# A change to a kernel

A Trainium2 kernel in raw Bass. Each change is traced through the code before it is run; then its result is given, and at the end why.

## The inputs

The reference program's inputs, by name, type and shape:

~~~text
x: float32 [4096, 128]
adj: int32 [4096, 4096]
L0_gnn_W: float32 [128, 128]
L0_gnn_a: float32 [256, 1]
L0_ffn_ln1_w: float32 [128]
L0_ffn_ln2_w: float32 [128]
L0_ffn_wq: float32 [128, 128]
L0_ffn_wk: float32 [64, 128]
L0_ffn_wv: float32 [64, 128]
L0_ffn_wo: float32 [128, 128]
L0_ffn_router_w: float32 [8, 128]
L0_ffn_w1: float32 [8, 341, 128]
L0_ffn_w2: float32 [8, 128, 341]
L0_ffn_w3: float32 [8, 341, 128]
L1_gnn_W_w: float32 [128, 128]
L1_gnn_W_b: float32 [128]
L1_gnn_a: float32 [256, 1]
L1_ffn_router_w1: float32 [128, 64]
L1_ffn_router_b1: float32 [64]
L1_ffn_router_w2: float32 [64, 6]
L1_ffn_router_b2: float32 [6]
L1_ffn_expert_w1: float32 [6, 128, 128]
L1_ffn_expert_b1: float32 [6, 128]
L1_ffn_expert_w2: float32 [6, 128, 128]
L1_ffn_expert_b2: float32 [6, 128]
L1_ffn_expert_w3: float32 [6, 128, 128]
L1_ffn_expert_b3: float32 [6, 128]
L2_gnn_W: float32 [128, 128]
L2_gnn_b: float32 [128]
L2_gnn_a: float32 [128, 1]
L2_ffn_Wg: float32 [128, 8]
L2_ffn_bg: float32 [8]
L2_ffn_bias: float32 [8]
L2_ffn_W1: float32 [8, 128, 256]
L2_ffn_b1: float32 [8, 256]
L2_ffn_W2: float32 [8, 256, 128]
L2_ffn_b2: float32 [8, 128]
L3_gnn_W: float32 [128, 128]
L3_gnn_b_W: float32 [128]
L3_gnn_a_vec: float32 [256]
L3_gnn_b_a: float32 [1]
L3_ffn_Wg: float32 [128, 8]
L3_ffn_bg: float32 [8]
L3_ffn_W1: float32 [8, 128, 256]
L3_ffn_b1: float32 [8, 256]
L3_ffn_W2: float32 [8, 256, 128]
L3_ffn_b2: float32 [8, 128]
~~~

## The kernel

This version passes the check below. Parts that the changes do not touch are left out, as marked.

~~~python
from contextlib import ExitStack, contextmanager
import numpy as np
import concourse.bass as bass
from concourse import mybir
ALU = mybir.AluOpType
ACT = mybir.ActivationFunctionType
AX = mybir.AxisListType
F32 = mybir.dt.float32
BF16 = mybir.dt.bfloat16
U8 = mybir.dt.uint8
I32 = mybir.dt.int32
RMAX = bass.bass_isa.ReduceOp.max
P = 128
N = 4096
D = 128
T = N // P
G = 4
NG = T // G
GW = G * P
IC = 1024
NI = N // IC
NB = IC // P
# ... lines 23 to 28 stand in the diff
    def __init__(self, tensor, width):
        self.tensor, self.width, self.used = tensor, width, 0
    def cut(self, shape, dt=F32, align=1):
        size = {F32: 4, I32: 4, BF16: 2, U8: 1}[dt]
        n = int(np.prod(shape[1:]))
        columns = -(-n * size // 4)
        start = -(-self.used // align) * align
        assert start + columns <= self.width, (shape, start, self.width)
        self.used = start + columns
        flat = self.tensor[0:shape[0], start:start + columns]
        if dt != F32:
            flat = flat.bitcast(dt)[:, 0:n]
        names = [f"d{i}" for i in range(len(shape) - 1)]
        if len(names) > 1:
            flat = flat.rearrange(f"p ({' '.join(names)}) -> p {' '.join(names)}", **dict(zip(names, shape[1:])))
        return flat
@contextmanager
def stage(k):
    marks, before = (k.work.used, k.banks.used), k.nc.snapshot_sems()
    yield
    k.work.used, k.banks.used = marks
# ... lines 50 to 56 left out
def is_later(count):
    return not isinstance(count, int) or count > 0
# ... lines 59 to 62 left out
class LayerNorm:
    def __init__(self, k, name):
        self.k = k
        self.mean2, self.diff, self.m2, self.std = (k.work.cut([P, T]) for _ in range(4))
        self.step_done, self.var_ready, self.std_ready = (
            k.nc.alloc_semaphore(f"{name}_ln_{n}") for n in ("step_done", "var_ready", "std_ready"))
    def vector_part(self, dve):
# ... lines 70 to 73 left out
        nc.vector.tensor_tensor(diff[:], even_mean, odd_mean, ALU.subtract).then_inc(step_done, 1)
        dve.wait_ge(step_done, 1)
        nc.vector.scalar_tensor_tensor(out=diff[:], in0=diff[:], scalar=0.25, in1=diff[:],
                                       op0=ALU.mult, op1=ALU.mult).then_inc(step_done, 1)
        dve.wait_ge(step_done, 2)
        nc.vector.scalar_tensor_tensor(out=k.var[:], in0=m2[:], scalar=1.0 / D, in1=diff[:],
                                       op0=ALU.mult, op1=ALU.add).then_inc(step_done, 1)
# ... lines 81 to 85 left out
        nc.vector.scalar_tensor_tensor(out=k.shift[:], in0=mean2[:], scalar=-0.5, in1=k.rstd[:],
                                       op0=ALU.mult, op1=ALU.mult).then_inc(step_done, 1)
# ... lines 88 to 91 left out
def gnn_layer(k, name, kind, load_adj=False):
    nc, d = k.nc, k.dram
    with stage(k), ExitStack() as ctx:
        sb = lambda shape, dt=F32: k.work.cut(shape, dt)
        t = {
            "V": sb([P, T, VW]),
            "a_row": sb([P, N]) if kind != "tanh" else None,
# ... lines 99 to 104 stand in the diff
def gnn_project(k, name, kind, t):
    nc, x = k.nc, k.x
    V, a_row, b_col, b_exp = t["V"], t["a_row"], t["b_col"], t["b_exp"]
    tanh = kind == "tanh"
    bias = k.dram.get(f"{name}_b_row")
    with stage(k), ExitStack() as ctx:
# ... lines 111 to 117 stand in the diff
        b_row, b_wide, bc = sb([P, D]), sb([P, P]), sb([P, 1])
        ba = sb([P, 1])
        aw_row = sb([P, D])
        const2 = sb([P, 2])
        xn = [sb([P, G, D]) for u in range(2)]
        xT = [sb([P, GW]) for u in range(2)]
# ... lines 124 to 135 stand in the diff
        v_done, v_taken, a_taken = sem("v_done"), sem("v_taken"), sem("a_taken")
        h_ready, h_tanh, h_summed, h_scaled, h_taken = (
# ... lines 138 to 148 stand in the diff
            loads += [(WT[:], dr[f"{name}_WT"]), (a2[:], dr[f"{name}_a2"])]
        if bias is not None:
            loads += [(b_row[:], bias.partition_broadcast(P))]
            if not tanh:
                loads += [(bc[:], dr[f"{name}_b_col"])]
        has_ba = f"{name}_ba" in dr
        if has_ba:
            loads += [(ba[:], dr[f"{name}_ba"].partition_broadcast(P))]
        @block.sync
        def _(sp):
            for out, src in loads:
                sp.dma_start(out, src).then_inc(weights_in, 16)
        @block.gpsimd
        def _(pool):
            nc.gpsimd.memset(V[:, :, D:VW], 1.0).then_inc(ones_set, 1)
            pool.wait_ge(top_ready, 1)
            nc.gpsimd.partition_all_reduce(b_all[:], b_top[:], P, RMAX).then_inc(top_all, 1)
        @block.tensor
        def _(pe):
            def transposes(g, u):
                pe.wait_ge(xn_ready, g + 1)
                if is_later(g - 1):
                    pe.wait_ge(xT_ready, g - 1)
                for j in range(G):
                    last = nc.tensor.transpose(xT_ps[u][:, j * P:(j + 1) * P], xn[u][:, j, :], k.ident[:])
                last.then_inc(tr_done, 1)
            def project(g, u):
                pe.wait_ge(xT_ready, g + 1)
# ... lines 177 to 189 stand in the diff
                transposes(u, u)
            pe.wait_ge(weights_in, 16 * len(loads))
            if not tanh:
                nc.tensor.matmul(wa_ps, WT[:], a2[:], start=True, stop=True).then_inc(wa_done, 1)
                if bias is not None:
                    pe.wait_ge(wide_ready, 1)
                    nc.tensor.matmul(c_ps, b_wide[:], a2[:], start=True, stop=True).then_inc(wa_done, 1)
                pe.wait_ge(wa_ready, 1)
# ... lines 198 to 201 left out
                project(u, u)
            with pe.Fori(1, NG // 2 - 1) as i:
                for u in range(2):
                    transposes(i * 2 + (2 + u), u)
                for u in range(2):
                    project(i * 2 + u, u)
            for u in range(2):
# ... lines 209 to 214 stand in the diff
            def copy_T(g, u):
                act.wait_ge(tr_done, g + 1)
                if is_later(g - 1):
                    act.wait_ge(v_done, g - 1)
                nc.scalar.activation(xT[u][:], xT_ps[u][:], ACT.Copy).then_inc(xT_ready, 1)
            def take(g, u):
                if tanh:
                    act.wait_ge(h_ready, g + 1)
                    nc.scalar.activation(h[u][:], h[u][:], ACT.Tanh).then_inc(h_tanh, 1)
                else:
                    act.wait_ge(v_done, g + 1)
                    nc.scalar.activation(a_row[:, bass.ds(g * GW, GW)], a_ps[u][:], ACT.Identity,
                                         bias=const2[:, 0:1]).then_inc(a_taken, 1)
            ln.scalar_part(act)
            for u in range(2):
                copy_T(u, u)
            for u in range(2):
                copy_T(2 + u, u)
            if not tanh:
                act.wait_ge(const_ready, 1)
            for u in range(2):
                take(u, u)
            with act.Fori(1, NG // 2 - 1) as i:
                for u in range(2):
                    copy_T(i * 2 + (2 + u), u)
                for u in range(2):
                    take(i * 2 + u, u)
# ... lines 242 to 248 stand in the diff
            def link(ins):
                links[0] += 1
                ins.then_inc(chain, 1)
                dve.wait_ge(chain, links[0])
            def normalise(g, u):
                if is_later(g - 1):
                    dve.wait_ge(tr_done, g - 1)
                for j in range(G):
                    at = bass.ds(g * G + j, 1)
                    last = nc.vector.tensor_scalar(xn[u][:, j:j + 1, :], x[:, at, :], k.rstd[:, at], k.shift[:, at],
                                                   ALU.mult, ALU.add)
                last.then_inc(xn_ready, 1)
            def take(g, u):
                dve.wait_ge(v_done, g + 1)
                at = bass.ds(g * G, G)
# ... lines 264 to 277 stand in the diff
                nc.vector.tensor_reduce(h_sum[:, at], h[u][:], AX.X, ALU.add).then_inc(h_summed, 1)
                dve.wait_ge(h_summed, g + 1)
                nc.vector.tensor_tensor(h[u][:], h[u][:], aw_row[:, None, :].to_broadcast([P, G, D]),
                                        ALU.mult).then_inc(h_scaled, 1)
                dve.wait_ge(h_scaled, g + 1)
                nc.vector.tensor_reduce(b_col[:, at], h[u][:], AX.X, ALU.add).then_inc(h_taken, 1)
# ... lines 284 to 295 stand in the diff
                        link(nc.vector.tensor_copy(const2[:], c_ps))
                        nc.vector.tensor_tensor(const2[:, 0:1], const2[:, 0:1], ba[:], ALU.add).then_inc(const_ready, 1)
                    else:
                        nc.vector.tensor_copy(const2[:], c_ps).then_inc(const_ready, 1)
                else:
                    nc.vector.memset(const2[:], 0.0).then_inc(const_ready, 1)
            for u in range(2):
# ... lines 303 to 305 left out
            if tanh:
                for u in range(2):
                    reduce_h(u, u)
            with dve.Fori(1, NG // 2 - 1) as i:
# ... lines 310 to 313 left out
                if tanh:
                    for u in range(2):
                        reduce_h(i * 2 + u, u)
            for u in range(2):
                take(NG - 2 + u, u)
            if tanh:
                for u in range(2):
# ... lines 321 to 349 stand in the diff
    tanh, elu = kind == "tanh", kind == "elu"
    STEPS = 4
    RING = 4
# ... lines 353 to 365 stand in the diff
        mask_ready, act_passed = sem("mask_ready"), sem("act_passed")
        block = ctx.enter_context(nc.Block())
        if load_adj:
            @block.sync
            def _(sp):
                def load(s, jt, ic, u):
                    if is_later(s - (RING - 1)):
                        sp.wait_ge(mask_ready, s - (RING - 1))
                    sp.dma_start(adj[u][:], k.dram["adjT"][bass.ds(jt * P, P), bass.ds(ic * IC, IC)]).then_inc(adj_in[u], 16)
                for u in range(RING):
                    load(u, u, 0, u)
                with sp.Fori(1, T // RING) as i:
                    for u in range(RING):
                        load(i * RING + u, i * RING + u, 0, u)
                with sp.Fori(1, NI) as ic:
                    with sp.Fori(0, T // RING) as i:
                        for u in range(RING):
                            load(ic * T + i * RING + u, i * RING + u, ic, u)
        @block.scalar
        def _(act):
            def exps(ic, i, u):
# ... lines 387 to 399 stand in the diff
                    nc.scalar.activation(low[:], low[:], ACT.Exp).then_inc(low_exp, 1)
            if tanh:
                take(0)
                with act.Fori(1, NI) as ic:
                    take(ic)
            else:
                for u in range(STEPS):
                    exps(0, 0, u)
                with act.Fori(1, T // STEPS) as i:
                    for u in range(STEPS):
                        exps(0, i, u)
                with act.Fori(1, NI) as ic:
# ... lines 412 to 421 left out
                    with act.Fori(2, T // STEPS) as i:
# ... lines 423 to 427 left out
        def _(dve):
            def weights(ic, i, u):
                cols = bass.ds(ic * IC, IC)
                if load_adj:
                    for v in (u, u + 1):
                        dve.wait_ge(adj_in[v], (ic * (T // RING) + i) * 16 + 16)
                        nc.vector.tensor_scalar(mask[:, bass.ds(i * STEPS + v, 1), cols], adj[v][:, None, :], 0.0, None,
                                                ALU.is_gt).then_inc(mask_ready, 1)
                for v in (u, u + 1):
                    s, at = ic * T + i * STEPS + v, bass.ds(i * STEPS + v, 1)
                    if load_adj:
                        dve.wait_ge(mask_ready, s + 1)
                    if is_later(s - 1):
                        dve.wait_ge(p_used, s - 1)
                    if tanh:
                        nc.vector.tensor_copy(p[v % 2][:, None, :], mask[:, at, cols]).then_inc(p_ready, 1)
                    else:
                        dve.wait_ge(e_ready, s + 1)
                        nc.vector.scalar_tensor_tensor(out=p[v % 2][:, None, :], in0=e[v % 2][:, None, :],
                                                       scalar=b_exp[:, at], in1=mask[:, at, cols],
                                                       op0=ALU.max, op1=ALU.mult).then_inc(p_ready, 1)
            def link(n, ins):
# ... lines 450 to 457 stand in the diff
                    link(links + 1, nc.vector.tensor_scalar(lone[:], num[:, :, D], 0.0, None, ALU.is_equal))
                    link(links + 2, nc.vector.scalar_tensor_tensor(out=den[:], in0=lone[:], scalar=float(N), in1=num[:, :, D],
                                                                   op0=ALU.mult, op1=ALU.add))
                    for b in range(NB):
                        nc.vector.scalar_tensor_tensor(out=num[:, b, 0:D], in0=all_sum[:], scalar=lone[:, b:b + 1],
                                                       in1=num[:, b, 0:D], op0=ALU.mult, op1=ALU.add)
                    link(links + 3, nc.vector.reciprocal(inv[:], den[:]))
            def finish_quotients(ic, links):
                before = links + (2 if tanh else 3)
                link(before + 1, nc.vector.tensor_tensor(num[:, :, 0:D], num[:, :, 0:D],
                                                         inv[:, :, None].to_broadcast([P, NB, D]), ALU.mult))
                if elu:
                    nc.vector.tensor_scalar(low[:], num[:, :, 0:D], 0.0, None, ALU.min).then_inc(low_ready, 1)
                    link(before + 2, nc.vector.tensor_scalar(num[:, :, 0:D], num[:, :, 0:D], 0.0, -1.0, ALU.max, ALU.add))
            def finish_x(ic, links):
                tiles = bass.ds(ic * NB, NB)
                if elu:
                    dve.wait_ge(low_exp, ic + 1)
                    link(links + 6, nc.vector.tensor_tensor(num[:, :, 0:D], num[:, :, 0:D], low[:], ALU.add))
                nc.vector.tensor_tensor(x[:, tiles, :], x[:, tiles, :], num[:, :, 0:D], ALU.add).then_inc(x_added, 1)
                dve.wait_ge(x_added, ic + 1)
                for b in range(NB):
                    tile_stats(k, bass.ds(ic * NB + b, 1))
            n_links = 3 if tanh else 6 if elu else 4
            for u in range(0, STEPS, 2):
                weights(0, 0, u)
            with dve.Fori(1, T // STEPS) as i:
                for u in range(0, STEPS, 2):
                    weights(0, i, u)
            with dve.Fori(1, NI) as ic:
# ... lines 488 to 495 left out
                with dve.Fori(2, T // STEPS) as i:
                    for u in range(0, STEPS, 2):
                        weights(ic, i, u)
            last = NI - 1, (NI - 1) * n_links
            finish_denominators(*last)
            finish_quotients(*last)
            finish_x(*last)
        @block.tensor
        def _(pe):
# ... lines 505 to 518 stand in the diff
                    step(ic, i, 0)
                    step(ic, i, 1)
                step(ic, T // 2 - 1, 0)
                step(ic, T // 2 - 1, 1, last=True)
            chunk(0)
            with pe.Fori(1, NI) as ic:
                chunk(ic)
def ffn_spec(s):
    return {
        0: dict(E=8, hidden=[128, 128, 85], kind="gated", router="softmax_norm"),
        1: dict(E=6, hidden=[128], kind="deep", router="softmax_twice"),
        2: dict(E=8, hidden=[128, 128], kind="relu", router="softmax"),
        3: dict(E=8, hidden=[128, 128], kind="gelu", router="mask"),
    }[s]
def ffn_layer(k, s):
    nc, name, spec = k.nc, f"L{s}f", ffn_spec(s)
    with stage(k), ExitStack() as ctx:
        sb = lambda shape, dt=F32: k.work.cut(shape, dt)
        t = {"xT": sb([P, N]), "logits": sb([P, T, spec["E"]]),
# ... lines 538 to 541 left out
def ffn_transpose(k, name, spec, t, src=None):
    nc, x, E = k.nc, k.x if src is None else src, spec["E"]
    deep, gated = spec["kind"] == "deep", spec["kind"] == "gated"
    RH = D // 2
    with stage(k), ExitStack() as ctx:
        sb = lambda shape, dt=F32: k.work.cut(shape, dt)
        sem = lambda n: nc.alloc_semaphore(f"{name}_t_{n}")
        ps = lambda shape: k.banks.cut(shape, align=512)
# ... lines 550 to 557 left out
        xT_ps = [ps([P, GW]) for u in range(2)]
        rh_ps = [ps([RH, GW]) for u in range(2)] if deep else None
        lg_ps = ps([P, 512])
# ... lines 561 to 565 left out
        dr = k.dram
        loads = [(r_w[:], dr[f"{name}_r_w"])]
        loads += [(ln2[:], dr[f"{name}_ln2"])] if gated else [(r_b[:], dr[f"{name}_r_b"].partition_broadcast(P))]
        if deep:
            loads += [(r_w1[:], dr[f"{name}_r_w1"]), (r_b1[:], dr[f"{name}_r_b1"])]
# ... lines 571 to 577 left out
        def _(dve):
# ... lines 579 to 586 left out
            def keep(g, u):
                dve.wait_ge(xs_ready, g + 1)
                nc.vector.tensor_copy(t["xT"][:, bass.ds(g * GW, GW)], xs[u][:]).then_inc(xT_ready, 1)
# ... lines 590 to 601 left out
            dve.wait_ge(weights_in, 16 * len(loads))
# ... lines 603 to 611 left out
        def _(act):
            def copy_T(g, u):
# ... lines 614 to 617 left out
                nc.scalar.activation(xs[u][:], xT_ps[u][:], ACT.Copy, scale=ln2[:] if gated else 1.0).then_inc(xs_ready, 1)
# ... lines 619 to 625 left out
            act.wait_ge(weights_in, 16 * len(loads))
# ... lines 627 to 643 left out
        def _(pe):
# ... lines 645 to 672 left out
            pe.wait_ge(weights_in, 16 * len(loads))
# ... lines 674 to 683 left out
def ffn_route(k, name, spec, t):
    nc, E, router = k.nc, spec["E"], spec["router"]
    logits, gates = t["logits"], t["gates"]
    with stage(k), ExitStack() as ctx:
        sb = lambda shape, dt=F32: k.work.cut(shape, dt)
        sem = lambda n: nc.alloc_semaphore(f"{name}_r_{n}")
        first = sb([P, E])
# ... lines 691 to 700 left out
        def _(act):
            if softmax:
                act.wait_ge(to_exp, 1)
                nc.scalar.activation(score[:], score[:], ACT.Exp).then_inc(exp_done, 1)
            if router in ("softmax", "softmax_twice"):
                act.wait_ge(to_exp, 2 if softmax else 1)
                nc.scalar.activation(two[:], two[:], ACT.Exp).then_inc(exp_done, 1)
        @block.vector
        def _(dve):
            links = [0]
            def link(ins):
                links[0] += 1
                ins.then_inc(chain, 1)
                dve.wait_ge(chain, links[0])
# ... lines 715 to 720 left out
            if softmax:
                reduce(top[0][:], logits[:], ALU.max)
                nc.vector.tensor_tensor(score[:], logits[:], wide(top[0]), ALU.subtract).then_inc(to_exp, 1)
# ... lines 724 to 746 left out
            elif router != "mask":
                nc.vector.tensor_tensor(two[:], top[1][:], top[0][:], ALU.subtract).then_inc(to_exp, 1)
# ... lines 749 to 756 left out
def ffn_experts(k, name, spec, t):
    nc, x, E, kind, hidden = k.nc, k.x, spec["E"], spec["kind"], spec["hidden"]
    xT, gates = t["xT"], t["gates"]
# ... lines 760 to 766 left out
    with stage(k), ExitStack() as ctx:
        sb = lambda shape, dt=F32: k.work.cut(shape, dt)
        sem = lambda n: nc.alloc_semaphore(f"{name}_e_{n}")
        ps = lambda shape: k.banks.cut(shape, align=512)
# ... lines 771 to 787 left out
        dr = k.dram
        loads = [(w_in[:], dr[f"{name}_w_in"]), (w_out[:], dr[f"{name}_w_out"])]
# ... lines 790 to 800 left out
        def _(pe):
            def first_product(c, n):
                e, m = units[n]
                lo, w = sum(hidden[:m]), hidden[m]
# ... lines 805 to 839 left out
            pe.wait_ge(weights_in, 16 * len(loads))
# ... lines 841 to 851 left out
        def _(act):
# ... lines 853 to 875 left out
            act.wait_ge(weights_in, 16 * len(loads))
# ... lines 877 to 891 left out
        def _(dve):
            def product(c, n):
# ... lines 894 to 897 left out
                nc.vector.tensor_tensor(hid[u][0:w, :], act_out[n % 2][0:w, :], up_ps[u][0:w, :], ALU.mult).then_inc(hid_ready, 1)
            n_chain = 2 if bias else 1
            def add(c, e):
                done = (c * E + e) * n_chain
                dve.wait_ge(out_done, (c * E + e) * M + M + HS)
                for b in range(G):
                    at = bass.ds(c * G + b, 1)
                    ins = nc.vector.scalar_tensor_tensor(out=x[:, at, :], in0=y_ps[e % 2][:, b:b + 1, :], scalar=gates[:, at, e:e + 1],
# ... lines 906 to 908 left out
                if bias:
                    for b in range(G):
                        at = bass.ds(c * G + b, 1)
                        ins = nc.vector.scalar_tensor_tensor(out=x[:, at, :], in0=b_out[:, e:e + 1, :], scalar=gates[:, at, e:e + 1],
# ... lines 913 to 920 left out
            dve.wait_ge(weights_in, 16 * len(loads))
            with dve.Fori(0, NG) as c:
# ... lines 923 to 932 left out
                for b in range(G):
                    tile_stats(k, bass.ds(c * G + b, 1))
def ffn0_layer(k):
    nc, name, spec = k.nc, "L0f", ffn_spec(0)
    with stage(k), ExitStack() as ctx:
        sb = lambda shape, dt=F32: k.work.cut(shape, dt)
        dram_r = nc.dram_tensor("r_scratch", (N, D), F32, kind="Internal").ap()
        causal_attention(k, dram_r)
        t = {"xT": sb([P, N]), "logits": sb([P, T, spec["E"]]),
# ... lines 942 to 948 left out
def rms_norm_scale(k, r, dram_r):
    nc = k.nc
    with stage(k), ExitStack() as ctx:
        sem = lambda n: nc.alloc_semaphore(f"rms_{n}")
        square = [k.work.cut([P, G, D]) for u in range(2)]
# ... lines 954 to 971 left out
        def _(dve):
            nc.vector.memset(k.shift[:], 0.0)
            for g in range(NG):
                dve.wait_ge(squared, g + 1)
                nc.vector.tensor_reduce(k.rstd[:, g * G:(g + 1) * G], square[g % 2][:], AX.X, ALU.add).then_inc(reduced, 1)
            dve.wait_ge(reduced, NG)
            nc.vector.tensor_scalar(k.rstd[:], k.rstd[:], 1.0 / D, 1e-6, ALU.mult, ALU.add).then_inc(sum_ready, 1)
            dve.wait_ge(root_ready, 1)
# ... lines 980 to 986 stand in the diff
                "v": k.work.cut([P, T, NKV, HV])}
        q_parts = k.nc.dram_tensor("q_parts", (PARTS, P, N), BF16, kind="Internal").ap()
        k_parts = k.nc.dram_tensor("k_parts", (PARTS, NKV * HD, N), BF16, kind="Internal").ap()
        attention_project(k, kept, q_parts, k_parts)
        attention_attend(k, kept, q_parts, dram_r)
def attention_project(k, kept, q_parts, k_parts):
    nc, x, d, ka, kb, v = k.nc, k.x, k.dram, kept["ka"], kept["kb"], kept["v"]
    scale = 1.0 / float(np.sqrt(np.float32(HD)))
    with stage(k), ExitStack() as ctx:
        sb = lambda shape, dt=F32: k.work.cut(shape, dt)
        sem = lambda n: nc.alloc_semaphore(f"ap_{n}")
        ps = lambda shape: k.banks.cut(shape, align=512)
# ... lines 999 to 1008 left out
        parts = [sb([P, PARTS, GW], BF16), sb([KW, PARTS, GW], BF16)]
        xT_ps = [ps([P, GW]) for u in range(2)]
        ln = LayerNorm(k, "ap")
        f_ps = [ps([P, 2, GW]), ps([P, 2, GW])]
        v_ps = [ps([P, GW]) for u in range(2)]
        weights_in = sem("weights_in")
        tables_in = [sem(f"tables_in{u}") for u in range(2)]
        scaled, rms_ready, ones_set, chain = sem("scaled"), sem("rms_ready"), sem("ones_set"), sem("chain")
        xn_ready, tr_done, xs_ready = sem("xn_ready"), sem("tr_done"), sem("xs_ready")
        f_done, v_done, v_taken = sem("f_done"), sem("v_done"), sem("v_taken")
        rotated, high_ready, rest_ready, mid_ready, parts_ready = (
            sem(n) for n in ("rotated", "high_ready", "rest_ready", "mid_ready", "parts_ready"))
        parts_out, parts_in = [sem("q_out"), sem("k_out")], sem("parts_in")
        block = ctx.enter_context(nc.Block())
        loads = [(w_q[:], d["at_w_q"]), (w_qr[:], d["at_w_qr"]), (w_k[:], d["at_w_k"]), (w_kr[:], d["at_w_kr"]),
                 (w_v[:], d["at_w_v"]), (ln1[:], d["at_ln1"])]
        def tables(sp, c):
            cols = slice(c * GW, (c + 1) * GW)
# ... lines 1027 to 1031 left out
        def _(sp):
            for out, src in loads:
# ... lines 1034 to 1036 left out
            for c in range(NG):
                cols = slice(c * GW, (c + 1) * GW)
# ... lines 1039 to 1059 left out
        def _(pe):
            pe.wait_ge(weights_in, 16 * len(loads))
            for c in range(NG + 1):
# ... lines 1063 to 1069 left out
                if c:
                    last, xT = c - 1, xs[(c - 1) % 2]
                    pe.wait_ge(xs_ready, c)
                    for n, (w, width) in enumerate((((w_q, w_qr), P), ((w_k, w_kr), KW))):
# ... lines 1074 to 1076 left out
                        nc.tensor.matmul(f_ps[n][0:width, 1, :], w[1][:], xT[:], start=True, stop=True).then_inc(f_done, 1)
                    if last >= 2:
                        pe.wait_ge(v_taken, last - 1)
# ... lines 1080 to 1084 left out
        def _(act):
# ... lines 1086 to 1088 left out
            act.wait_ge(weights_in, 16 * len(loads))
            for c in range(NG + 1):
                if c < NG:
# ... lines 1092 to 1094 left out
                    nc.scalar.activation(xs[c % 2][:], xT_ps[c % 2][:], ACT.Copy, scale=ln1[:]).then_inc(xs_ready, 1)
                if c:
                    last = c - 1
                    for n in range(2):
# ... lines 1099 to 1101 left out
                        nc.scalar.activation(parts[n][:, 0, :], full[n][:], ACT.Copy).then_inc(high_ready, 1)
                    for n in range(2):
                        act.wait_ge(rest_ready, 2 * last + n + 1)
                        nc.scalar.activation(parts[n][:, 1, :], rest[n][:], ACT.Copy).then_inc(mid_ready, 1)
        @block.vector
        def _(dve):
            links = [0]
            def link(ins):
                links[0] += 1
                ins.then_inc(chain, 1)
                dve.wait_ge(chain, links[0])
# ... lines 1113 to 1121 left out
            for c in range(NG + 1):
# ... lines 1123 to 1130 left out
                if c:
# ... lines 1132 to 1135 left out
                    for n, (w, mul) in enumerate(((P, scale), (KW, 1.0))):
# ... lines 1137 to 1139 left out
                        nc.vector.scalar_tensor_tensor(out=rest[n][:], in0=f_ps[n][0:w, 1, :], scalar=mul,
                                                       in1=sin[last % 2][0:w, :], op0=ALU.mult, op1=ALU.mult).then_inc(rotated, 1)
                        dve.wait_ge(rotated, 4 * last + 2 * n + 1)
                        nc.vector.tensor_tensor(full[n][:], full[n][:], rest[n][:], ALU.add).then_inc(rotated, 1)
                    for n in range(2):
                        dve.wait_ge(high_ready, 2 * last + n + 1)
                        dve.wait_ge(rotated, 4 * last + 2 * n + 2)
                        nc.vector.tensor_tensor(rest[n][:], full[n][:], parts[n][:, 0, :], ALU.subtract).then_inc(rest_ready, 1)
                    dve.wait_ge(v_done, last + 1)
                    nc.vector.tensor_copy(v[:, last * G:(last + 1) * G, :, 0:HD],
                                          v_ps[last % 2][:, 0:G * KW].rearrange("p (t h e) -> p t h e", t=G, e=HD)).then_inc(v_taken, 1)
                    for n in range(2):
                        dve.wait_ge(rest_ready, 2 * last + n + 1)
                        dve.wait_ge(mid_ready, 2 * last + n + 1)
                        nc.vector.tensor_tensor(parts[n][:, 2, :], rest[n][:], parts[n][:, 1, :], ALU.subtract).then_inc(parts_ready, 1)
def attention_attend(k, kept, q_parts, dram_r):
    nc, x, d, ka, kb, v = k.nc, k.x, k.dram, kept["ka"], kept["kb"], kept["v"]
    with stage(k), ExitStack() as ctx:
        sb = lambda shape, dt=F32: k.work.cut(shape, dt)
        sem = lambda n: nc.alloc_semaphore(f"at_{n}")
        ps = lambda shape: k.banks.cut(shape, align=512)
        SCANS, UNITS = G * NH, G * NKV
# ... lines 1162 to 1174 left out
        s_ps = [ps([P, 2, GW]) for u in range(2)]
        acc = ps([P, NKV, GW])
# ... lines 1177 to 1182 left out
        s_done, p_ready, p_used, chain = sem("s_done"), sem("p_ready"), sem("p_used"), sem("chain")
# ... lines 1184 to 1188 left out
        loads = [(w_o[:], d["at_w_o"]), (tri[:], d["at_tri"]), (triT[:], d["at_triT"])]
# ... lines 1190 to 1221 left out
        def _(pool):
            nc.gpsimd.memset(zeros, 0.0).then_inc(constants_ready, 1)
            def copy_values(c, sc):
                for j in range(G):
                    at = units_before(c) + sc * UNITS + j * NKV
                    if is_later(at - UNITS + NKV):
                        pool.wait_ge(p_used, at - UNITS + NKV)
                    nc.gpsimd.tensor_copy(v_now[:, j, :, :], v[:, bass.ds(sc * G + j, 1), :, :]).then_inc(v_copied, 1)
# ... lines 1230 to 1235 left out
        def _(pe):
            def scan(c, sc, n, diagonal=False):
                b, head = n // NH, n % NH
                at, width = scans_before(c) + sc * SCANS + n, (b + 1) * P if diagonal else GW
# ... lines 1240 to 1247 left out
            def scores(c, sc, n, diagonal=False):
                j, kv = n // NKV, n % NKV
                at, lo = units_before(c) + sc * UNITS + n, j * P if diagonal else 0
# ... lines 1251 to 1259 left out
            def values(c, sc, n, diagonal=False):
# ... lines 1261 to 1264 left out
                lo = j * P if diagonal else 0
                for h in range(2):
                    ins = nc.tensor.matmul(acc[64 * h:64 * h + HV, kv, lo:GW], v_now[:, j, kv, :],
                                           p[kv][:, h, lo:GW], start=False, stop=diagonal and j == G - 1,
                                           skip_group_check=True)
                ins.then_inc(p_used, 1)
# ... lines 1271 to 1284 left out
            nc.tensor.transpose(s_ps[0][0:G * NH, 1, 0:P], top[:], k.ident[:]).then_inc(top_done, 1)
            for c in range(NG):
                if c:
                    pe.wait_ge(sums_copied, NKV * c)
                for kv in range(NKV):
                    nc.tensor.matmul(acc[:, kv, :], zeros, constants[:].rearrange("p n t -> p (n t)"), start=True, stop=False,
                                     skip_group_check=True)
# ... lines 1292 to 1316 left out
                if c + 1 < NG:
                    pe.wait_ge(top_ready, c + 2)
                    nc.tensor.transpose(s_ps[0][0:G * NH, 1, 0:P], top[:], k.ident[:]).then_inc(top_done, 1)
# ... lines 1320 to 1325 left out
        def _(act):
            def exps(c, sc, n, diagonal=False):
                j, kv = n // NKV, n % NKV
                at, lo = units_before(c) + sc * UNITS + n, j * P if diagonal else 0
                act.wait_ge(s_done, at + 1)
                if is_later(at - 1):
                    act.wait_ge(p_used, at - 1)
                nc.scalar.activation(p[kv][:, :, lo:GW], s_ps[kv][:, :, lo:GW], ACT.Exp).then_inc(p_ready, 1)
            def copy_top(c):
# ... lines 1335 to 1337 left out
                nc.scalar.activation(top_row[:], s_ps[0][0:G * NH, 1, 0:P], ACT.Copy, scale=-1.0).then_inc(top_copied, 1)
            act.wait_ge(weights_in, 16 * len(loads))
            nc.scalar.activation(ident16, k.ident[:], ACT.Copy).then_inc(constants_ready, 1)
            nc.scalar.activation(tri16, tri[:], ACT.Copy).then_inc(constants_ready, 1)
            nc.scalar.activation(triT16, triT[:], ACT.Copy).then_inc(constants_ready, 1)
            copy_top(0)
            for c in range(NG):
# ... lines 1345 to 1350 left out
                act.wait_ge(p_used, units_before(c + 1))
                for kv in range(NKV):
                    nc.scalar.activation(sums[kv][:], acc[:, kv, :], ACT.Copy).then_inc(sums_copied, 1)
                act.wait_ge(y_tr_done, c + 1)
                nc.scalar.activation(yT[:], s_ps[0][:, 0, :], ACT.Copy).then_inc(yT_ready, 1)
# ... lines 1356 to 1358 left out
        def _(dve):
            links = [0]
            def link(ins):
                links[0] += 1
                ins.then_inc(chain, 1)
                dve.wait_ge(chain, links[0])
            def greatest(c, sc, n, diagonal=False):
                b, head = n // NH, n % NH
                dve.wait_ge(scan_done, scans_before(c) + sc * SCANS + n + 1)
                nc.vector.tensor_reduce(tops[:, b, head, bass.ds(sc, 1)], scan_ps[n % 2][:, 0:(b + 1) * P if diagonal else GW],
                                        AX.X, ALU.max).then_inc(scan_taken, 1)
            def greatest_of_all(c):
# ... lines 1371 to 1373 left out
                nc.vector.tensor_reduce(top[:].rearrange("p (h b) -> p b h", h=NH), tops[:], AX.X, ALU.max).then_inc(top_ready, 1)
# ... lines 1375 to 1379 left out
            for c in range(NG):
# ... lines 1381 to 1388 left out
                for n in range(SCANS):
                    if n == 2:
# ... lines 1391 to 1394 left out
                        for kv in range(NKV):
                            for h in range(2):
                                ins = nc.vector.tensor_tensor(y[:, :, kv * 2 + h, :], sums_q[kv][:, h, :, 0:HD],
# ... lines 1398 to 1416 left out
def load_all(k):
    nc, parts = k.nc, 4
    with stage(k), ExitStack() as ctx:
# ... lines 1420 to 1422 left out
        tiles = T // parts
# ... lines 1424 to 1448 left out
def program(nc, dram, out, first=0, last=8):
    with ExitStack() as ctx:
        k = Kernel(nc, dram)
        k.out = out
        sb = lambda n, shape, dt=F32: ctx.enter_context(nc.sbuf_tensor(n, shape, dt))
# ... lines 1454 to 1459 left out
        k.banks = Workspace(ctx.enter_context(nc.psum_tensor("banks", [P, BANKS * 512], F32)), BANKS * 512)
# ... lines 1461 to 1471 left out
def lay_out(w):
    c = np.ascontiguousarray
    a = {"x": w["x"], "adjT": c(w["adj"].T), "ident": np.eye(P, dtype=np.float32)}
    for n, W, vec in ((0, w["L0_gnn_W"], w["L0_gnn_a"]), (1, w["L1_gnn_W_w"], w["L1_gnn_a"]),
                      (3, w["L3_gnn_W"].T, w["L3_gnn_a_vec"])):
# ... lines 1477 to 1486 left out
    def outward(W):
        e, h, d = W.shape
        tiles = -(-h // P)
# ... lines 1490 to 1498 left out
    for n, W in (("q", w["L0_ffn_wq"]), ("k", w["L0_ffn_wk"])):
# ... lines 1500 to 1522 left out
def kernel(**inputs):
# ... lines 1524 to 1527 left out
    for name, a in lay_out({n: np.asarray(v) for n, v in inputs.items()}).items():
        arrays[f"in_{name}_dram"] = a
        dram[name] = nc.dram_tensor(f"in_{name}_dram", a.shape, mybir.dt.from_np(a.dtype), kind="ExternalInput").ap()
# ... lines 1531 to 1533 left out
~~~

## The check

Each version is built for the chip and then run in the instruction-level simulator with its race detector on. The run must end, and the outputs must be finite and agree with the reference within bounds. A version can fail by a data race, a semaphore race, a deadlock, NaN or inf, wrong values, a read of memory that it has not written, or a refusal by the build. The simulator fills memory that was never written with NaN and refuses most reads of bytes that still belong to an earlier tile.

## Change 1, to the kernel above

~~~diff
--- before.py
+++ after.py
@@ -23,6 +23,7 @@
 VW = D + 1
 ROW_MAX = 70.0
 EPS = 1e-5
+PARTS = 3
 WORK = 19638
 BANKS = 8
 class Workspace:
@@ -99,6 +100,7 @@
             "b_col": sb([P, T]),
             "b_exp": sb([P, T]),
             "all_sum": sb([P, D]),
+            "V_parts": sb([P, T, PARTS, VW], BF16) if kind == "tanh" else None,
         }
         gnn_project(k, name, kind, t)
         gnn_attend(k, name, kind, t, load_adj)
@@ -111,7 +113,8 @@
         sb = lambda shape, dt=F32: k.work.cut(shape, dt)
         sem = lambda n: nc.alloc_semaphore(f"{name}_{n}")
         ps = lambda shape: k.banks.cut(shape, align=512)
-        W, WT = sb([P, D]), sb([P, D])
+        W_b, WT = sb([P, VW]), sb([P, D])
+        W = W_b[:, 0:D]
         a2 = sb([P, 2])
         wa = sb([P, 2])
         wa_wide = sb([P, P])
@@ -124,12 +127,13 @@
         h = [sb([P, G, D]) for u in range(2)] if tanh else None
         h_sum = sb([P, T]) if tanh else None
         b_top, b_all = sb([P, 1]), sb([P, 1])
-        v_sum = sb([P, D])
+        v_sum, v_part = sb([P, D]), sb([P, NG, D])
+        limit = sb([P, 1])
         xT_ps = [ps([P, GW]) for u in range(2)]
-        v_ps = [ps([P, G, D]) for u in range(2)]
+        v_ps = [ps([P, G, 256]) for u in range(2)]
         a_ps = [ps([P, GW]) for u in range(2)]
-        s_ps = ps([P, 512])
-        b_ps, wa_ps, c_ps, sum_ps = s_ps[:, 0:T], s_ps[:, 64:66], s_ps[:, 68:70], s_ps[:, 128:128 + D]
+        s_ps = a_ps[1]
+        wa_ps, c_ps, sum_ps = s_ps[:, 64:66], s_ps[:, 68:70], s_ps[:, 128:128 + D]
         weights_in, ones_set = sem("weights_in"), sem("ones_set")
         wa_done, wa_ready, const_ready, wide_ready = (sem(n) for n in ("wa_done", "wa_ready", "const_ready", "wide_ready"))
         xn_ready, tr_done, xT_ready = sem("xn_ready"), sem("tr_done"), sem("xT_ready")
@@ -138,11 +142,15 @@
             sem(n) for n in ("h_ready", "h_tanh", "h_summed", "h_scaled", "h_taken"))
         chain, top_ready, top_all, shifted, exp_ready = (
             sem(n) for n in ("chain", "top_ready", "top_all", "shifted", "exp_ready"))
+        b_taken, v_summed = sem("b_taken"), sem("v_summed")
+        weight_ready, high_ready, v_scaled, rest_ready, mid_ready = (
+            sem(n) for n in ("weight_ready", "high_ready", "v_scaled", "rest_ready", "mid_ready"))
+        V_parts, SPLITS = t["V_parts"], 4
         vsum_ready, sum_done = sem("vsum_ready"), sem("sum_done")
         block = ctx.enter_context(nc.Block())
         ln = LayerNorm(k, name)
         dr = k.dram
-        loads = [(W[:], dr[f"{name}_W"])]
+        loads = [(W, dr[f"{name}_W"])]
         if tanh:
             loads += [(aw_row[:], dr[f"{name}_a_row"].partition_broadcast(P))]
         else:
@@ -177,13 +185,14 @@
                 if is_later(g - 1):
                     pe.wait_ge(v_taken, g - 1)
                     if not tanh:
+                        pe.wait_ge(b_taken, g - 1)
+                width = D if tanh else VW
+                for j in range(G):
+                    last = nc.tensor.matmul(v_ps[u][:, j, 0:width], xT[u][:, j * P:(j + 1) * P], W_b[:, 0:width],
+                                            start=True, stop=True)
+                if not tanh:
+                    if is_later(g - 1):
                         pe.wait_ge(a_taken, g - 1)
-                for j in range(G):
-                    block_T = xT[u][:, j * P:(j + 1) * P]
-                    last = nc.tensor.matmul(v_ps[u][:, j, :], block_T, W[:], start=True, stop=True)
-                    if not tanh:
-                        nc.tensor.matmul(b_ps[:, bass.ds(g * G + j, 1)], block_T, wa[:, 1:2], start=True, stop=True)
-                if not tanh:
                     last = nc.tensor.matmul(a_ps[u][:], wa_wide[:], xT[u][:], start=True, stop=True)
                 last.then_inc(v_done, 1)
             for u in range(2):
@@ -209,6 +218,7 @@
                 project(NG - 2 + u, u)
             if not tanh:
                 pe.wait_ge(vsum_ready, 1)
+                pe.wait_ge(a_taken, NG)
                 nc.tensor.matmul(sum_ps, k.ones[:], v_sum[:], start=True, stop=True).then_inc(sum_done, 1)
         @block.scalar
         def _(act):
@@ -242,7 +252,20 @@
             for u in range(2):
                 take(NG - 2 + u, u)
             act.wait_ge(shifted, 1)
-            nc.scalar.activation(b_exp[:], b_col[:], ACT.Exp, scale=1.0 if tanh else 0.2).then_inc(exp_ready, 1)
+            nc.scalar.activation(b_exp[:], b_exp[:], ACT.Exp, scale=1.0 if tanh else 0.2).then_inc(exp_ready, 1)
+            if tanh:
+                act.wait_ge(weight_ready, 1)
+                act.wait_ge(ones_set, 1)
+                act.wait_ge(v_taken, NG)
+                for n in range(SPLITS + 1):
+                    if n < SPLITS:
+                        for at in range(n * T // SPLITS, (n + 1) * T // SPLITS):
+                            ins = nc.scalar.activation(V_parts[:, at, 0, :], V[:, at, :], ACT.Copy, scale=b_exp[:, at:at + 1])
+                        ins.then_inc(high_ready, 1)
+                    if n:
+                        tiles = slice((n - 1) * T // SPLITS, n * T // SPLITS)
+                        act.wait_ge(rest_ready, n)
+                        nc.scalar.activation(V_parts[:, tiles, 1, :], V[:, tiles, :], ACT.Copy).then_inc(mid_ready, 1)
         @block.vector
         def _(dve):
             links = [0]
@@ -264,14 +287,19 @@
                 if tanh:
                     if is_later(g - 1):
                         dve.wait_ge(h_taken, g - 1)
-                    nc.vector.tensor_tensor(h[u][:], v_ps[u][:], b_row[:, None, :].to_broadcast([P, G, D]),
+                    nc.vector.tensor_tensor(h[u][:], v_ps[u][:, :, 0:D], b_row[:, None, :].to_broadcast([P, G, D]),
                                             ALU.add).then_inc(h_ready, 1)
-                    nc.vector.tensor_copy(V[:, at, 0:D], v_ps[u][:]).then_inc(v_taken, 1)
+                    nc.vector.tensor_copy(V[:, at, 0:D], v_ps[u][:, :, 0:D]).then_inc(v_taken, 1)
                 elif bias is not None:
-                    nc.vector.tensor_tensor(V[:, at, 0:D], v_ps[u][:], b_row[:, None, :].to_broadcast([P, G, D]),
+                    nc.vector.tensor_tensor(V[:, at, 0:D], v_ps[u][:, :, 0:D], b_row[:, None, :].to_broadcast([P, G, D]),
                                             ALU.add).then_inc(v_taken, 1)
                 else:
-                    nc.vector.tensor_copy(V[:, at, 0:D], v_ps[u][:]).then_inc(v_taken, 1)
+                    nc.vector.tensor_copy(V[:, at, 0:D], v_ps[u][:, :, 0:D]).then_inc(v_taken, 1)
+                if not tanh:
+                    nc.vector.tensor_copy(b_col[:, at], v_ps[u][:, :, D]).then_inc(b_taken, 1)
+                    dve.wait_ge(v_taken, g + 1)
+                    nc.vector.tensor_reduce(v_part[:, bass.ds(g, 1), :], V[:, at, 0:D].rearrange("p t d -> p d t"),
+                                            AX.X, ALU.add).then_inc(v_summed, 1)
             def reduce_h(g, u):
                 at = bass.ds(g * G, G)
                 dve.wait_ge(h_tanh, g + 1)
@@ -284,12 +312,18 @@
             ln.vector_part(dve)
             for u in range(2):
                 normalise(u, u)
+            def low_part(dve, n):
+                tiles = slice(n * T // SPLITS, (n + 1) * T // SPLITS)
+                dve.wait_ge(rest_ready, n + 1)
+                dve.wait_ge(mid_ready, n + 1)
+                nc.vector.tensor_tensor(V_parts[:, tiles, 2, :], V[:, tiles, :], V_parts[:, tiles, 1, :], ALU.subtract)
             dve.wait_ge(weights_in, 16 * len(loads))
             if not tanh:
                 if bias is not None:
                     nc.vector.tensor_copy(b_wide[:], bc[:, 0:1].to_broadcast([P, P])).then_inc(wide_ready, 1)
                 dve.wait_ge(wa_done, 1 if bias is None else 2)
                 link(nc.vector.tensor_copy(wa[:], wa_ps))
+                nc.vector.tensor_copy(W_b[:, D:VW], wa[:, 1:2])
                 nc.vector.tensor_copy(wa_wide[:], wa[:, 0:1].to_broadcast([P, P])).then_inc(wa_ready, 1)
                 if bias is not None:
                     if has_ba:
@@ -321,29 +355,43 @@
                     reduce_h(NG - 2 + u, u)
                 dve.wait_ge(h_taken, NG)
             else:
-                dve.wait_ge(v_taken, NG)
-                link(nc.vector.tensor_scalar(b_col[:], b_ps, const2[:, 1:2], None, ALU.add))
+                dve.wait_ge(b_taken, NG)
+                link(nc.vector.tensor_scalar(b_col[:], b_col[:], const2[:, 1:2], None, ALU.add))
             nc.vector.tensor_reduce(b_top[:], b_col[:], AX.X, ALU.max).then_inc(top_ready, 1)
             if not tanh:
-                nc.vector.tensor_reduce(v_sum[:], V[:, :, 0:D].rearrange("p t d -> p d t"), AX.X, ALU.add).then_inc(vsum_ready, 1)
+                dve.wait_ge(v_summed, NG)
+                nc.vector.tensor_reduce(v_sum[:], v_part[:].rearrange("p t d -> p d t"), AX.X, ALU.add).then_inc(vsum_ready, 1)
             dve.wait_ge(top_all, 1)
-            nc.vector.tensor_scalar(b_col[:], b_col[:], b_all[:], None, ALU.subtract).then_inc(shifted, 1)
             if not tanh:
+                link(nc.vector.tensor_scalar(limit[:], b_all[:], -1.0, ROW_MAX / 0.8, ALU.mult, ALU.add))
+                nc.vector.tensor_scalar(b_exp[:], b_col[:], b_all[:], None, ALU.subtract).then_inc(shifted, 1)
+                link(nc.vector.tensor_scalar(b_all[:], b_all[:], 0.2, None, ALU.mult))
+                nc.vector.tensor_scalar(b_col[:], b_col[:], b_all[:], None, ALU.subtract)
                 dve.wait_ge(a_taken, NG)
-                link(nc.vector.tensor_scalar(a_row[:], a_row[:], b_all[:], 0.8, ALU.add, ALU.mult))
-                nc.vector.tensor_scalar(a_row[:], a_row[:], ROW_MAX, None, ALU.min)
+                nc.vector.tensor_scalar(a_row[:], a_row[:], limit[:], None, ALU.min)
                 dve.wait_ge(sum_done, 1)
                 nc.vector.tensor_copy(t["all_sum"][:], sum_ps)
             else:
+                nc.vector.tensor_scalar(b_exp[:], b_col[:], b_all[:], None, ALU.subtract).then_inc(shifted, 1)
                 dve.wait_ge(exp_ready, 1)
                 link(nc.vector.tensor_scalar(h_sum[:], h_sum[:], 0.0, None, ALU.not_equal))
-                link(nc.vector.tensor_tensor(b_exp[:], b_exp[:], h_sum[:], ALU.mult))
+                nc.vector.tensor_tensor(b_exp[:], b_exp[:], h_sum[:], ALU.mult).then_inc(weight_ready, 1)
+                dve.wait_ge(weight_ready, 1)
                 dve.wait_ge(ones_set, 1)
                 dve.wait_ge(v_taken, NG)
-                with dve.Fori(0, T // 4) as i:
-                    for u in range(4):
-                        at = bass.ds(i * 4 + u, 1)
-                        nc.vector.tensor_scalar(V[:, at, :], V[:, at, :], b_exp[:, at], None, ALU.mult)
+                for n in range(SPLITS):
+                    lo, tiles = n * T // SPLITS, slice(n * T // SPLITS, (n + 1) * T // SPLITS)
+                    dve.wait_ge(high_ready, n + 1)
+                    with dve.Fori(0, T // SPLITS // 4) as i:
+                        for u in range(4):
+                            at = bass.ds(i * 4 + (lo + u), 1)
+                            nc.vector.tensor_scalar(V[:, at, :], V[:, at, :], b_exp[:, at], None, ALU.mult).then_inc(v_scaled, 1)
+                    dve.wait_ge(v_scaled, (n + 1) * T // SPLITS)
+                    nc.vector.tensor_tensor(V[:, tiles, :], V[:, tiles, :], V_parts[:, tiles, 0, :],
+                                            ALU.subtract).then_inc(rest_ready, 1)
+                    if n:
+                        low_part(dve, n - 1)
+                low_part(dve, SPLITS - 1)
 def gnn_attend(k, name, kind, t, load_adj):
     nc, x, mask = k.nc, k.x, k.mask
     V, a_row, b_col, b_exp, all_sum = t["V"], t["a_row"], t["b_col"], t["b_exp"], t["all_sum"]
@@ -353,13 +401,19 @@
     with stage(k), ExitStack() as ctx:
         sb = lambda shape, dt=F32: k.work.cut(shape, dt)
         sem = lambda n: nc.alloc_semaphore(f"{name}_m_{n}")
-        p = [sb([P, IC]) for u in range(2)]
+        p = [sb([P, IC], BF16 if tanh else F32) for u in range(2)]
         e = [sb([P, IC]) for u in range(2)] if not tanh else None
         num = sb([P, NB, VW])
         den, lone, inv, lone_inv = (sb([P, NB]) for _ in range(4))
         low = sb([P, NB, D]) if elu else None
         adj = [sb([P, IC], I32) for u in range(RING)] if load_adj else None
-        acc = k.banks.cut([P, NB, 256], align=512)
+        V_parts = t["V_parts"]
+        acc_width = 512 if tanh else 256
+        acc = k.banks.cut([P, NB, acc_width], align=512)
+        per_bank, used = 512 // acc_width, PARTS * VW if tanh else VW
+        num_parts = V[:].rearrange("p t d -> p (t d)")[:, 0:NB * used].rearrange("p (b n d) -> p b n d", b=NB, d=VW) if tanh else None
+        AH = NB // 2
+        half_taken, parts_added = sem("half_taken"), sem("parts_added")
         e_ready, p_ready, p_used, acc_taken = (sem(n) for n in ("e_ready", "p_ready", "p_used", "acc_taken"))
         chain, low_ready, low_exp, x_added = (sem(n) for n in ("chain", "low_ready", "low_exp", "x_added"))
         adj_in = [sem(f"adj_in{u}") for u in range(RING)]
@@ -387,13 +441,17 @@
                 s = ic * T + i * STEPS + u
                 if is_later(s - 1):
                     wait_apart(act, p_ready, s - 1, act_passed)
-                nc.scalar.activation(e[u % 2][:], a_row[:, bass.ds(ic * IC, IC)], ACT.Exp,
+                nc.scalar.activation(e[u % 2][:], a_row[:, bass.ds(ic * IC, IC)], ACT.Exp, scale=0.8,
                                      bias=b_col[:, bass.ds(i * STEPS + u, 1)]).then_inc(e_ready, 1)
             def take(ic):
                 act.wait_ge(p_used, ic * T + T)
                 if is_later(ic):
                     act.wait_ge(x_added, ic)
-                nc.scalar.activation(num[:], acc[:, :, 0:VW], ACT.Copy).then_inc(acc_taken, 1)
+                if tanh:
+                    nc.scalar.activation(num_parts[:, 0:AH, :, :].rearrange("p b n d -> p b (n d)"), acc[:, 0:AH, 0:used],
+                                         ACT.Copy).then_inc(acc_taken, 1)
+                else:
+                    nc.scalar.activation(num[:], acc[:, :, 0:VW], ACT.Copy).then_inc(acc_taken, 1)
             def low_half(ic):
                 if elu:
                     act.wait_ge(low_ready, ic + 1)
@@ -450,8 +508,17 @@
                 ins.then_inc(chain, 1)
                 dve.wait_ge(chain, n)
             def finish_denominators(ic, links):
+                if tanh:
+                    dve.wait_ge(p_used, ic * T + T)
+                    nc.vector.tensor_copy(num_parts[:, AH:NB, :, :].rearrange("p b n d -> p b (n d)"),
+                                          acc[:, AH:NB, 0:used]).then_inc(half_taken, 1)
+                    dve.wait_ge(half_taken, ic + 1)
                 dve.wait_ge(acc_taken, ic + 1)
                 if tanh:
+                    nc.vector.tensor_tensor(num[:], num_parts[:, :, 1, :], num_parts[:, :, 2, :], ALU.add).then_inc(parts_added, 1)
+                    dve.wait_ge(parts_added, ic * 2 + 1)
+                    nc.vector.tensor_tensor(num[:], num[:], num_parts[:, :, 0, :], ALU.add).then_inc(parts_added, 1)
+                    dve.wait_ge(parts_added, ic * 2 + 2)
                     link(links + 1, nc.vector.tensor_scalar(den[:], num[:, :, D], 1e-37, None, ALU.max))
                     link(links + 2, nc.vector.reciprocal(inv[:], den[:]))
                 else:
@@ -505,14 +572,17 @@
             def step(ic, i, u, first=False, last=False):
                 s = ic * T + i * 2 + u
                 pe.wait_ge(p_ready, s + 1)
+                at = bass.ds(i * 2 + u, 1)
                 for b in range(NB):
-                    ins = nc.tensor.matmul(acc[:, b, 0:VW], p[u][:, b * P:(b + 1) * P], V[:, bass.ds(i * 2 + u, 1), :],
-                                           start=first and b % 2 == 0, stop=last, skip_group_check=True)
+                    ins = nc.tensor.matmul(acc[:, b, 0:used], p[u][:, b * P:(b + 1) * P], V_parts[:, at, :, :] if tanh else V[:, at, :],
+                                           start=first and b % per_bank == 0, stop=last, skip_group_check=True)
                 ins.then_inc(p_used, 1)
                 return ins
             def chunk(ic):
                 if is_later(ic):
                     pe.wait_ge(acc_taken, ic)
+                    if tanh:
+                        pe.wait_ge(half_taken, ic)
                 step(ic, 0, 0, first=True)
                 step(ic, 0, 1)
                 with pe.Fori(1, T // 2 - 1) as i:
@@ -980,7 +1050,6 @@
             nc.vector.reciprocal(k.rstd[:], k.rstd[:])
 NH, NKV, HD = 4, 2, 32
 HV = HD + 1
-PARTS = 3
 def causal_attention(k, dram_r):
     with stage(k):
         kept = {"ka": k.work.cut([P, NKV, N], BF16), "kb": k.work.cut([2 * HD + 1, NKV, N], BF16),
~~~

### Trace

1. The diff in order.
- `PARTS = 3` moves to the top, and the late copy is deleted.
- `V_parts` [P, 32, 3, 129] BF16 is added for tanh.
- `W` becomes a view of `W_b` [P, 129].
- `v_part` and `limit` are cut; `v_ps` widens to [P, G, 256]; `s_ps` becomes `a_ps[1]`; `b_ps` goes.
- Semaphores: `b_taken`, `v_summed`, `weight_ready`, `high_ready`, `v_scaled`, `rest_ready`, `mid_ready`.
- `project` multiplies by `W_b` and waits on `b_taken`; its `a_taken` wait moves down. `sum_ps` waits `a_taken`.
- ACT exponentiates `b_exp` in place and, for tanh, writes parts 0 and 1.
- DVE copies `b_col`, sums by group, fills column D of `W_b`, rewrites the shift arithmetic, and splits V.
- Attend: `p` in BF16 for tanh, `acc` one bank per block, `num_parts` over V, `half_taken`, `parts_added`, exp with scale 0.8.

2. Space. PSUM in project is xT_ps 2 banks, v_ps 2 × 1024 words = 4 banks, a_ps 2 banks: 8 of 8. Tanh attend: 8 × 512 words, also 8 banks. SBUF words for tanh: t = 4128 + 32 + 32 + 128 + 6192 = 10512; project adds about 5164, total 15676 of 19638. Non-tanh attend at its largest: 8416 + 2048 + 2048 + 1032 + 32 + 1024 + 4096 = 18696, unchanged by the diff; 942 words remain. Fits.

3. Column D of `W_b`. Who writes it? The DMA fills 0:D. DVE does `link(...wa...)`, then `tensor_copy(W_b[:, D:VW], wa[:, 1:2])`, then the `wa_wide` copy, which increments `wa_ready`. PE waits `wa_ready` 1 and `weights_in`. VectorE is strict FIFO per the Trainium skill's PSUM page, so the later instruction's completion increment covers the earlier copy. For tanh the width is D, so column D is never read.

4. `project` trips. Group 0 and 1: no back-waits. Group 2 (u=0): `v_taken` ≥ 1 and `b_taken` ≥ 1 before v_ps[0] is overwritten, then `a_taken` ≥ 1 before a_ps[0]. Group 7: 6 of each. Each count belongs to the earlier group in the same slot. Two 129-wide outputs share a bank (offsets 0 and 256), each with `start=True, stop=True`; start clears bits, not data, and nothing accumulates. `v_done` sits on the last matmul, and matmuls complete in order. No gap.

5. `s_ps = a_ps[1]`. `wa_ps` is read before `wa_ready`. `c_ps` is copied to `const2` after `wa_ready`, so could project(1,1) overwrite columns 68:70 first? No printed PE line between `wa_ready` and `project(u, u)` waits on `const_ready`; lines 198 to 201 are left out. Two of those four are needed for transposes of groups 2 and 3 (ACT performs `copy_T(2 + u, u)`, and the PE loop starts at group 4), and one is the `for` over project. One is spare. The old `b_ps` writes shared the bank with `c_ps` and were the very next project writes, so the old code needed the same guard against a bank collision. The deciding line is unseen; no fault is shown, and some risk remains.

6. `sum_ps`. PE waits `vsum_ready` and `a_taken` 8, so ACT has read the last a_ps[1]. DVE reads after `sum_done`. Ordered.

7. Group sums. `take` waits `v_taken` g+1 on its own copy, then reduces V[:, 4 tiles, 0:D] into v_part row g, output [P, 1, D] for an input reducing to [P, D]. Element counts match at 128. `v_summed` 8 precedes the reduction to `v_sum`. Whether the builder objects to the unit dimension is not printed; `tops[..., bass.ds(sc, 1)]` already carries an extra unit dimension.

8. Shift arithmetic, not tanh. Old exponent: 0.8(a + m) + b − m = 0.8a + b − 0.2m, capped where 0.8(a + m) = 70. New: `limit` = 87.5 − m caps a, `b_col` = b − 0.2m, ACT scale 0.8. The same. `b_exp` = b − m, exponentiated with scale 0.2: the same. Does `b_all` change too early? `limit` is linked; the `b_exp` instruction reads `b_all` ahead of the 0.2 write, with no wait between the two; that write is linked before `b_col` reads it. `b_col` rewriting races no ACT read, since ACT now reads `b_exp`. `b_taken` 8 covers the early `const2` write and all `b_col` copies.

9. Tanh split, n=0. ACT waits `weight_ready`, `ones_set`, `v_taken` 8 and writes part 0 for tiles 0–7 from unscaled V; the increment follows the eighth. DVE waits `high_ready` 1, scales tiles 0–7 (i = 0, 1 by u = 0..3), waits `v_scaled` 8, subtracts part 0, sets `rest_ready` 1. n=1: ACT writes tiles 8–15, then waits `rest_ready` 1 and writes part 1 of tiles 0–7; DVE does its own tiles, then low_part(0) waits `mid_ready` 1. End: ACT n=4 waits `rest_ready` 4, and low_part(3) waits `mid_ready` 4. Could they wait on each other? ACT issues high n+1 before it needs rest n+1, and DVE asks for mid n only after rest n+1. No cycle. Final `v_scaled` is 32.

10. Attend, tanh. `num_parts` uses 8 × 387 = 3096 of V's 4128 words. PE reads `V_parts`, so V is dead there. ACT copies banks 0–3 and DVE banks 4–7, both after `p_used` 32(ic+1): no shared bank. PE re-enters after `acc_taken` and `half_taken` reach ic. ACT's next write of `num_parts` waits `x_added` ic, set after DVE's reads for ic−1. `parts_added` goes 1, 2, then 3, 4: agrees with `ic * 2 + 1` and `+ 2`. Each bank gets `start` on its first step, since `b % 1 == 0`; 387 columns fit in 512. Operands are both BF16; the mask is exact in BF16, and three parts carry about fp32 precision.

11. Does `half_taken` make a cycle? PE chunk(ic) now needs DVE's finish_denominators(ic−1). weights(ic, 0, 0) needs `p_used` up to ic·32, available. weights(ic, 0, 2) needs ic·32 + 1, which needs PE's first step. So the finish must precede weights(ic, 0, 2). Lines 488 to 495 are left out: eight lines, room for four `weights` calls, three finishes and one tuple. An alternating order puts the finish after the first pair and is safe; the opposite order would hang. Printed lines do not decide it. `dve.Fori(2, ...)` fits alternation.

12. Weighing. No printed line shows a fault. The riskiest new access is the DVE half copy of `acc` with PE gated on `half_taken`; `dve.wait_ge(p_used, ic * T + T)` and `pe.wait_ge(half_taken, ic)` order the data, and progress rests on the unseen order of step 11. Next is `c_ps` in step 5. The forecast is a pass, with a hang the likeliest alternative.

Verdict before the run: it passes the check (chance of passing: 80 in 100).

### Result

The version passed the check.

## Why change 1 passed

A near version deadlocked:

~~~text
DeadlockException: Deadlock detected!
simulate(): machine quiescent with 14 timeline(s) still parked — deadlock:
  Core 0: PE waits for ACT, ACT waits for PE.
  The program has branches, so an instruction said to be still to come may never run.
  Core 0: PE is stuck at I-416 (Matmult, kernel.py:196): L0g_a_taken (Sem111) is 0 and must be >= 1. ACT I-502 (Activation, kernel.py:235) would add 1, but comes 2 instructions after I-499, where ACT is stuck; 5 more instructions would add to it.
[cut]
~~~

From that version to this one:

~~~diff
--- before.py
+++ after.py
@@ -132,6 +132,6 @@
         xT_ps = [ps([P, GW]) for u in range(2)]
         v_ps = [ps([P, G, 256]) for u in range(2)]
-        a_ps = ps([P, GW])
-        s_ps = ps([P, 512])
+        a_ps = [ps([P, GW]) for u in range(2)]
+        s_ps = a_ps[1]
         wa_ps, c_ps, sum_ps = s_ps[:, 64:66], s_ps[:, 68:70], s_ps[:, 128:128 + D]
         weights_in, ones_set = sem("weights_in"), sem("ones_set")
@@ -192,7 +192,7 @@
                                             start=True, stop=True)
                 if not tanh:
-                    if is_later(g):
-                        pe.wait_ge(a_taken, g)
-                    last = nc.tensor.matmul(a_ps[:], wa_wide[:], xT[u][:], start=True, stop=True)
+                    if is_later(g - 1):
+                        pe.wait_ge(a_taken, g - 1)
+                    last = nc.tensor.matmul(a_ps[u][:], wa_wide[:], xT[u][:], start=True, stop=True)
                 last.then_inc(v_done, 1)
             for u in range(2):
@@ -219,4 +219,5 @@
             if not tanh:
                 pe.wait_ge(vsum_ready, 1)
+                pe.wait_ge(a_taken, NG)
                 nc.tensor.matmul(sum_ps, k.ones[:], v_sum[:], start=True, stop=True).then_inc(sum_done, 1)
         @block.scalar
@@ -233,5 +234,5 @@
                 else:
                     act.wait_ge(v_done, g + 1)
-                    nc.scalar.activation(a_row[:, bass.ds(g * GW, GW)], a_ps[:], ACT.Identity,
+                    nc.scalar.activation(a_row[:, bass.ds(g * GW, GW)], a_ps[u][:], ACT.Identity,
                                          bias=const2[:, 0:1]).then_inc(a_taken, 1)
             ln.scalar_part(act)
~~~

The fragile place is `a_ps` in `gnn_project`, where PE and ACT wait on each other in opposite orders. ACT issues `copy_T(2 + u, u)` for both slots before its first `take`, and `copy_T(3, 1)` waits `v_done` 2, so project(1) must finish before any `a_taken` increment.

Here project(1) has no `a_taken` wait, because the guard is `if is_later(g - 1):` and each slot has its own `a_ps[u]`. Project(2) waits `a_taken` 1. ACT issues take(0) before copy_T(4), so the wait can be met. In the loop, copy_T(4) and copy_T(5) need `v_done` 3 and 4, which need only `a_taken` 1 and 2.

The near version had one `a_ps` and `pe.wait_ge(a_taken, g)`, so project(1) waited `a_taken` 1. The message shows PE I-416 stuck there, with `L0g_a_taken` 0. ACT I-502, which would add 1, comes 2 instructions after stuck I-499. I-499 is likely copy_T(3)'s activation, waiting for `v_done` 2. The rule comes from the code's wait order and the message: a wait cannot be met by an increment queued behind a wait on it.

With `sum_ps` inside `a_ps[1]`, `pe.wait_ge(a_taken, NG)` holds its matmul until take(7) has read that bank.

On a chip. No chip run of this version is shown, and a pass in the simulator leaves that open.

The trace in hindsight. The outcome was right, but the real risk was missed. Step 4 checked slot reuse on `a_taken` and never followed ACT's order, `copy_T(2 + u, u)` before `take`; step 12 named `half_taken` as riskiest.

One false statement: step 5 says the old `b_ps` writes "were the very next project writes". Each j first wrote `v_ps[u][:, j, :]`, then `b_ps`.

Step 3's claim that a later increment "covers the earlier copy" rests on the FIFO statement it cites.

Steps 5 and 11 rested on left-out lines. The pass shows that, in the simulator, the `c_ps` read was not flagged as a race and the finish order did not hang. It also answers step 7's builder doubt. The recounted totals, 15676 and 18696 words, hold.

To carry over. When a PSUM tile shared by PE and ACT gains or loses a buffer, run both engines' first trips in issue order and check that each back-wait's increment is not queued behind a wait on the blocked instruction.
